# A change to a kernel

A Trainium2 kernel in raw Bass. Each change is traced through the code before it is run; then its result is given, and at the end why.

## The inputs

From the reference program:

~~~python
kernel_name = 'mk_lm_tower_d1_tok_ids768_r4_295233'
~~~

The reference program's inputs, by name, type and shape:

~~~text
x: int32 [32, 256]
mask_BS_i1_0: int32 [32, 256]
L0_tok_emb_word: float32 [8000, 192]
L0_tok_emb_pos: float32 [1024, 192]
L0_tok_emb_ln_s: float32 [192]
L0_tok_emb_ln_b: float32 [192]
L0_tok_Wq: float32 [4, 192, 192]
L0_tok_bq: float32 [4, 192]
L0_tok_Wk: float32 [4, 192, 192]
L0_tok_bk: float32 [4, 192]
L0_tok_Wv: float32 [4, 192, 192]
L0_tok_bv: float32 [4, 192]
L0_tok_Wo: float32 [4, 192, 192]
L0_tok_bo: float32 [4, 192]
L0_tok_ln1_s: float32 [4, 192]
L0_tok_ln1_b: float32 [4, 192]
L0_tok_W1: float32 [4, 192, 768]
L0_tok_b1: float32 [4, 768]
L0_tok_W2: float32 [4, 768, 192]
L0_tok_b2: float32 [4, 192]
L0_tok_ln2_s: float32 [4, 192]
L0_tok_ln2_b: float32 [4, 192]
L0_attn_W_attn: float32 [192, 576]
L0_attn_b_attn: float32 [576]
L0_attn_W_proj: float32 [192, 192]
L0_attn_b_proj: float32 [192]
L0_ffn_gate_weight: float32 [16, 192]
L0_ffn_Wg: float32 [16, 768, 192]
L0_ffn_Wu: float32 [16, 768, 192]
L0_ffn_Wd: float32 [16, 192, 768]
L0_ffn_Ws_g: float32 [384, 192]
L0_ffn_Ws_u: float32 [384, 192]
L0_ffn_Ws_d: float32 [192, 384]
~~~

## The kernel

This version passes the check below. Parts that the changes do not touch are left out, as marked.

~~~python
import numpy as np
import concourse.bass as bass
from concourse import mybir
from collections import namedtuple
from contextlib import ExitStack
F32 = mybir.dt.float32
BF16 = mybir.dt.bfloat16
I32 = mybir.dt.int32
ALU = mybir.AluOpType
ACT = mybir.ActivationFunctionType
AX = mybir.AxisListType.X
P = 128
D = 192
DC = 96
NH = 12
DH = 16
S = 256
W = 64
T = S // P
FF = 768
FC = FF // P
FS = 384
FSC = FS // P
E = 16
NST = 2
SLOTS = 6
STK = P
D64 = 64
SIG0 = D + D64
XROW = SIG0 + E
NEG_BAND = -1.0e30
NEG_KEY = -1.0e30
M_FLOOR = -4.0e9
SCALE = 0.25
ST = (0, 1)
BAND_COLS = [(0, 0, 192), (192, 64, 192)]
CAUSAL_Q = [(0, 0, 128), (128, 0, 256)]
CAUSAL_K = [(0, 0, 256), (256, 128, 128)]
SCOLS = 384
# ... lines 40 to 43 left out
MASK_LINKS = 1
# ... lines 45 to 48 left out
FIRST_LINKS = 15
EMBED_AHEAD = 2
NPAIR = 3
UP_BEGIN = (0, 1, 2)
# ... lines 53 to 58 stand in the diff
        m = np.zeros((P, SCOLS), np.float32)
        for t, (c, f0, w) in enumerate(ranges):
# ... lines 61 to 71 left out
    far = cols(BAND_COLS, lambda a, b: np.where((np.abs(a // W - b // W) <= 1) & (np.abs(a - b) > W), -NEG_BAND, 0.0))
# ... lines 73 to 78 left out
    rope = np.zeros((P, T, 3, DH), np.float32)
# ... lines 80 to 87 left out
    before = same & (r[:, None] < r[None, :])
# ... lines 89 to 99 left out
def wait_apart(eng, sem, value, held, held_value):
    eng.lower_val(value)
    eng.wait_ge(held, held_value)
    eng.wait_ge(sem, value)
# ... lines 104 to 120 left out
        self.sem = {k: [sems(f"{tag}_{k}{s}") for s in ST] for k in counts}
        sems.lift([x for k in lifted for x in self.sem[k]])
    def value(self, key, it, k=None):
        n = self.n[key]
        return it * n + ((n if k is None else k) + (key in self.lifted))
    def wait(self, eng, key, s, it, k=None):
        assert k != 0 or key in self.lifted, key
        eng.wait_ge(self.sem[key][s], self.value(key, it, k))
    def wait_apart(self, eng, key, s, it, k, held, held_value):
        wait_apart(eng, self.sem[key][s], self.value(key, it, k), held, held_value)
    def inc(self, ins, key, s):
        ins.then_inc(self.sem[key][s], 16 if key in ("h_in", "am_in", "h_st", "x_st", "y_st", "s_st", "xp", "mr", "mT", "r_in") else 1)
def build(nc, a, out, B, L, V):
    ctx = ExitStack()
    with ctx:
        N = B * S
        NT = N // P
        PAIRS = B // NST
        NIT = L * PAIRS
        CAP = N // E * 2
        hbuf = nc.dram_tensor("hbuf", [(L + 1) * N + NST * S, D], F32, kind="Internal").ap()
        xs = nc.dram_tensor("xs", [N, XROW], F32, kind="Internal").ap()
        sd = nc.dram_tensor("sd", [E, N], F32, kind="Internal").ap()
        am_d = nc.dram_tensor("am_d", [B + NST, SCOLS], F32, kind="Internal").ap()
        ids_d = nc.dram_tensor("ids_d", [E, CAP], I32, kind="Internal").ap()
        tower(nc, a, hbuf, am_d, xs, sd, out, B, L, V)
        route(nc, a, xs, sd, ids_d, out, N, CAP)
def tower(nc, a, hbuf, am_d, xs, sd, out, B, L, V):
    N = B * S
    NT = N // P
    PAIRS = B // NST
    NIT = L * PAIRS
    with ExitStack() as ctx:
        sb = lambda name, shape, dt: ctx.enter_context(nc.sbuf_tensor(name, shape, dt))
        sbs = lambda name, shape, dt: [sb(f"{name}{s}", shape, dt) for s in ST]
        sem = Semaphores(nc)
        banks = [ctx.enter_context(nc.psum_tensor(f"banks{s}", [P, 4, 512], F32)) for s in ST]
        bank = [[banks[s][:, i, :] for i in range(4)] for s in ST]
# ... lines 159 to 168 left out
        eye = sb("eye", [P, P], F32)
        eyeb = sb("eyeb", [P, P], BF16)
        maskf = sb("maskf", [P, 4, SCOLS], F32)
# ... lines 172 to 180 stand in the diff
        hcur = sbs("hcur", [P, T, D], F32)
        hTa = sbs("hTa", [DC + 1, 2, S], F32)
        hT = sbs("hT", [DC + 1, 2, S], F32)
        nT = sbs("nT", [P, 2, S], F32)
        qk = sbs("qk", [P, T, 2, NH, DH], F32)
# ... lines 186 to 196 left out
        NPT = 8
        pT = sbs("pT", [P, NPT, SCOLS], F32)
        amb = sbs("amb", [P, SCOLS], F32)
        mseq = sbs("mseq", [P, SCOLS], BF16)
# ... lines 201 to 204 left out
        h1 = sbs("h1", [P, T, D], F32)
        hout = sbs("hout", [P, T, D], F32)
        stt = sbs("stt", [P, T, 6], F32)
        mv = sbs("mv", [P, T, 2], F32)
        ve = sbs("ve", [P, T], F32)
# ... lines 210 to 218 stand in the diff
        est = sbs("est", [P, T, 6], F32)
        emv = sbs("emv", [P, T, 2], F32)
# ... lines 221 to 224 left out
        PADW = S + 2 * W
        mi = sb("mi", [B, S], I32)
        mw = [sb("mw0", [B, PADW], F32), sb("mw1", [B, PADW], F32)]
# ... lines 228 to 231 left out
        sT = sbs("sT", [E, S], F32)
        w_qk, w_v, w_back, w_ffn = sem("w_qk"), sem("w_v"), sem("w_back"), sem("w_ffn")
# ... lines 234 to 239 stand in the diff
            h_in=16, r_in=16, hT_ps=1, hT=1, qk_ps=2, v_ps=1, qk=2, v=1, stk=1, xp=32,
            qh=2, sc1=NH, mx=NH // 2, m=1, mr=16, mT=16, sc2=NH, p=NH, pv=NH, ot=1, otT_ps=2, att=1,
            aT_ps=1, aT=1, wo_ps=1, var1=1, rstd1=1, h1=1, h1T_ps=1, h1T=1)
# ... lines 243 to 249 stand in the diff
        flat_tok = lambda x: x[:].rearrange("p t d -> p (t d)")
        flat_pT = lambda s: pT[s][:].rearrange("p a b -> p (a b)")
        def pe_transposes(src, dst):
# ... lines 253 to 275 left out
        def pe_v(ph, pe, V):
            s = V.s
            dst = bank[s][0]
# ... lines 279 to 285 left out
        def pe_mask(ph, dst, mask):
            part = lambda x: x[:, 0:SCOLS]
            if ph is not tok:
                part = lambda x: x[:, 0:SCOLS].rearrange("p (x c) -> p x c", c=P)[:, 0:3:2, :]
            nc.tensor.matmul(part(dst), eyeb[:], part(mask), start=True, stop=ph is not tok)
        def pe_scores1(ph, pe, F, K, h, masks, qcols, causal):
# ... lines 292 to 296 left out
            if h == 0 and K:
                ph.wait(pe, "y" if causal else "r2", K.s, K.it, 0)
# ... lines 299 to 302 left out
            dst = bank[s][h % 4]
            pe_mask(ph, dst, maskb[:, masks, :])
            for t, (c0, f0, w) in enumerate(qcols):
                last = nc.tensor.matmul(dst[:, c0:c0 + w], qT[s][:, h, t * P:(t + 1) * P],
# ... lines 307 to 328 stand in the diff
            if g == 0:
                ph.wait(pe, "v", s, K.it)
            if g == 2 and ph is not tok:
                ph.wait(pe, "sT", s, K.it, 0)
            ph.wait(pe, "p", s, K.it, 4 * g + 4)
            dst = bank[s][2 + g // 2]
# ... lines 335 to 373 left out
        def up_bank(s, f):
# ... lines 375 to 502 left out
        def act_top(ph, act, G):
            s = G.s
            ph.wait(act, "xp", s, G.it, 0)
            for t in range(T):
                ph.wait(act, "qk_ps", s, G.it, t + 1)
                ph.inc(nc.scalar.activation(stack[s][:, t].rearrange("p s h (m d) -> p (s h) m d", d=DH)[:, :, 0, :],
                                            bank[s][1 + t][:, 0:2 * D].rearrange("p (x d) -> p x d", d=DH), ACT.Copy,
                                            scale=live[:, bass.ds(G.pair * (NST * T) + s * T + t, 1)]), "qh", s)
        def act_qk(ph, act, G):
            s = G.s
            for t in range(T):
                ph.wait(act, "qk_ps", s, G.it, t + 1)
                ph.inc(nc.scalar.copy(qk[s][:, t].rearrange("p s h d -> p (s h d)"), bank[s][1 + t][:, 0:2 * D]), "qk", s)
        def act_probabilities(ph, act, K):
            s = K.s
            for h in range(NH):
# ... lines 519 to 525 stand in the diff
            ph.inc(nc.scalar.copy(oT[s][:, 2 * S:3 * S], bank[s][3][:, 0:S]), "ot", s)
        def act_hidden(ph, act, G):
            ph.wait(act, "hT_ps", G.s, G.it)
            ph.inc(nc.scalar.copy(hTa[G.s][0:DC], bank[G.s][0][0:DC, :]), "hT", G.s)
# ... lines 530 to 598 left out
        class Chain:
# ... lines 600 to 606 left out
            def inc(self, ins):
                self.k += 1
                ins.then_inc(self.ph.sem[self.key][self.s], 1)
            def wait(self):
                self.dve.wait_ge(self.ph.sem[self.key][self.s], self.base + self.k)
            def wait_apart(self, held, held_value):
                wait_apart(self.dve, self.ph.sem[self.key][self.s], self.base + self.k, held, held_value)
            def end(self):
                assert self.k == self.ph.n[self.key], (self.key, self.k)
# ... lines 616 to 675 left out
        def dve_split(ph, dve, ch, F):
            s = F.s
            flat = lambda x: x[:].rearrange("p t s h d -> p (t s h) d")
            top = stack[s][:].rearrange("p t s h (m d) -> p (t s h) m d", d=DH)[:, :, 0, :]
# ... lines 680 to 695 left out
        def dve_row_max(ph, dve, F, p, qcols):
            s = F.s
            ph.wait(dve, "sc1", s, F.it, 2 * p + 2)
            src, at = banks[s][:, 2 * (p % 2):2 * (p % 2) + 2, :], slice(2 * p, 2 * p + 2)
# ... lines 700 to 777 left out
        def vector_token(ph, dve, G, V, F, K, B, X=None):
# ... lines 779 to 914 left out
            ph.inc(nc.gpsimd.tensor_tensor(mseq[s][:], maskf[:, 1, :], amb[s][:], ALU.add), "ms", s)
# ... lines 916 to 931 left out
        def pool_token(ph, pool, G, V, F, K, B, X=None):
# ... lines 933 to 952 left out
        def sp_maxima(ph, sp, F, held, held_value):
            s = F.s
            ph.wait_apart(sp, "m", s, F.it, None, held, held_value)
            sp.wait_ge(held, held_value)
            ph.inc(sp.dma_start_transpose(mrT[s][:], mrow[s][:].rearrange("p t c -> p (t c)")), "mr", s)
            ph.wait_apart(sp, "mr", s, F.it, None, held, held_value)
            sp.wait_ge(held, held_value)
            ph.inc(sp.dma_start(qkT[s][DC + 1:DC + 3, 0:NH, :], mrT[s][0:2 * NH].rearrange("p t c -> p (t c)")), "mT", s)
        def turn(s, it, pair, layer):
            return Turn(s, it, pair, (layer + 1) * 16, (layer + 1) * 16, (layer + 1) * 32, (layer + 1) * 64)
        def embed_turn(s, it):
            return Turn(s, it, None, None, None, None, None)
        def token_layers(eng, half_of, embeds=False):
            X = lambda s, it: (embed_turn(s, it + EMBED_AHEAD),) if embeds else ()
# ... lines 967 to 979 left out
        def two_halves(eng, half_of, l, i, X=lambda s, it: ()):
# ... lines 981 to 1014 left out
        def first_dve(dve):
            n = [0]
            def link(ins):
                n[0] += 1
                ins.then_inc(first, 1)
                dve.wait_ge(first, n[0])
            dve.wait_ge(ids_in, 16)
            nc.vector.memset(ids[:, NT:], 0)
            link(nc.vector.tensor_copy(idf[:], ids_raw[:]))
# ... lines 1024 to 1032 stand in the diff
                width = PADW - sh
                nc.vector.tensor_copy(mw[1 - src][:, width:PADW], mw[src][:, width:PADW])
                link(nc.vector.tensor_tensor(mw[1 - src][:, 0:width], mw[src][:, 0:width],
                                             mw[src][:, sh:sh + width], ALU.max))
                src = 1 - src
# ... lines 1038 to 1040 left out
            for s in ST:
                nc.vector.memset(vaug[s][:], 0.0)
                nc.vector.memset(mrow[s][:], 0.0)
                nc.vector.memset(stack[s][:, :, :, :, DC:], 0.0).then_inc(kb_ok, 1)
            dve.wait_ge(kb_ok, 2)
            for s in ST:
                nc.vector.memset(vaug[s][:, :, :, DH:DH + 1], 1.0)
                nc.vector.memset(stack[s][:, :, 0, :, DC:DC + 1], 1.0)
                nc.vector.memset(stack[s][:, :, 1, :, DC + 1:DC + 3], -1.0).then_inc(c_ok, 1)
            nc.vector.memset(ve[0][:], 1.0).then_inc(c_ok, 1)
            nc.vector.memset(ve[1][:], 1.0).then_inc(c_ok, 1)
            for s in ST:
                nc.vector.memset(hTa[s][DC:DC + 1], 1.0)
                nc.vector.memset(hT[s][DC:DC + 1], 1.0)
# ... lines 1055 to 1095 stand in the diff
                def load_am(pair, s):
                    tok.inc(sp.dma_start(amb[s][:], am_d[bass.ds(pair * NST + s, 1), :].to_broadcast([P, SCOLS])), "am_in", s)
                def first_rows(s):
                    sp.wait_ge(tok.sem["h_in"][s], 16)
                    for r in (0, (L + 1) * N):
                        rows = hbuf[r + s * S:r + (s + 1) * S, :]
# ... lines 1102 to 1137 stand in the diff
                    sp.dma_start(wqk[:], a["wqkv"][bass.ds(l, 1), :, :, 0:2 * D].rearrange("o p c n -> (o p) c n")).then_inc(w_qk, 16)
                def load_v(l):
                    sp.dma_start(wv[:], a["wqkv"][bass.ds(l, 1), :, :, 2 * D:3 * D].rearrange("o p c n -> (o p) c n")).then_inc(w_v, 16)
                def load_back(l):
                    sp.dma_start(wo[:], a["wo"][bass.ds(l, 1)].rearrange("o p c n -> (o p) c n")).then_inc(w_back, 16)
                    sp.dma_start(vec[:], a["vec"][bass.ds(l, 1), 4 * D:7 * D].to_broadcast([P, 3 * D])).then_inc(w_back, 16)
                def load_ffn(l):
                    for dst, key in ((w1, "w1"), (w2, "w2")):
                        sp.dma_start(dst[:], a[key][bass.ds(l, 1)].rearrange("o p c n -> (o p) c n")).then_inc(w_ffn, 16)
                    sp.dma_start(vec2[:], a["vec"][bass.ds(l, 1), 7 * D:9 * D].to_broadcast([P, 2 * D])).then_inc(w_ffn, 16)
                    sp.dma_start(b1[:], a["b1"][bass.ds(l, 1)].rearrange("o p n -> (o p) n")).then_inc(w_ffn, 16)
                def half(G, V, F, K, B, load=None, embedded=False, X=None):
                    if F:
# ... lines 1151 to 1191 stand in the diff
                    two(PAIRS - 3, next_qk)
                    half(new(0, it + 2, 0), turn(1, it + 1, n + 1, l), turn(0, it + 1, -1, l), turn(1, it, n, l),
                         turn(0, it, n, l), next_v)
                    half(new(1, it + 2, 0), new(0, it + 2, 0), turn(1, it + 1, -1, l), turn(0, it + 1, n + 1, l),
                         turn(1, it, n, l))
                    half(new(0, it + 3, 1), new(1, it + 2, 0), new(0, it + 2, 0), turn(1, it + 1, n + 1, l),
                         turn(0, it + 1, n + 1, l), next_back)
                    half(new(1, it + 3, 1), new(0, it + 3, 1), new(1, it + 2, 0), new(0, it + 2, 0),
# ... lines 1200 to 1219 stand in the diff
                layer(L - 1, True)
                sp.wait_ge(w_qk, 16 * (L + 1))
# ... lines 1222 to 1224 left out
                for s in ST:
                    sp.wait_ge(gathered[s], 16 * T * (PAIRS - s))
                    sp.wait_ge(z_out[s], 16 * (PAIRS + 1))
# ... lines 1228 to 1230 left out
                    sp.wait_ge(tok.sem["am_in"][s], 16 * (NIT + 1))
# ... lines 1232 to 1235 left out
            def _(pool):
                nc.gpsimd.memset(half[:], -0.5).then_inc(half_ok, 1)
                pool.wait_ge(ids_ok, 1)
# ... lines 1239 to 1246 left out
                pool.wait_ge(c_ok, 9)
# ... lines 1248 to 1250 left out
                token_layers(act, scalar_token)
# ... lines 1252 to 1267 stand in the diff
            common, tb=2, x0=1, var0=1, rstd0=1, lg_ps=1, ex=1, sig=1, sh_ps=FC, sg=3, sh=3, sT_ps=1, sT=1,
            dn_ps=1, y=1, x_st=16, s_st=16, y_st=16, nl=2, nm=1, sl=CAUSAL_STACK_LINKS, fl=MAX_LINKS, bl=CAUSAL_BACK_LINKS,
# ... lines 1270 to 1272 left out
        with nc.Block() as block:
            @block.sync
            def _(sp):
                sp.dma_start(gw[:], a["gw"]).then_inc(c_in, 16)
                def load_h(i, s):
                    rows = hbuf[bass.ds(i * (NST * S) + (L * N + s * S), S), :]
                    car.inc(sp.dma_start(hcur[s][:], rows.rearrange("(t p) d -> p t d", p=P)), "h_in", s)
                def sync_half(ph, sp, G, V, F, K, B):
                    if F:
# ... lines 1282 to 1309 stand in the diff
                for s in ST:
# ... lines 1311 to 1317 left out
            def _(pool):
                for s in ST:
                    input_rstd(car, pool, s, 0)
# ... lines 1321 to 1338 stand in the diff
    LEN = N // SEG
    NBLK = LEN // P
    NTILE = SEG * NBLK
    G = CAP // P
    HALF = 512
    NHALF = CAP // HALF
    y_out = out.rearrange("b s d -> (b s) d")
    U = (0, 1)
    with ExitStack() as ctx:
        sem = Semaphores(nc)
# ... lines 1349 to 1351 left out
        before = sel("before", [P, P], F32)
# ... lines 1353 to 1378 left out
        sb = lambda name, shape, dt: ctx.enter_context(nc.sbuf_tensor("exp_" + name, shape, dt))
        eye = sb("eye_x", [P, P], F32)
        wg = [sb(f"wg{u}", [P, 2, FF], F32) for u in U]
        wu = [sb(f"wu{u}", [P, 2, FF], F32) for u in U]
# ... lines 1383 to 1385 left out
        xT = sb("xT", [P, 2, CAP], F32)
        hid = sb("hid", [P, NHALF, FC, HALF], F32)
        sg = [sb(f"sg{u}", [P, HALF], F32) for u in U]
        yb = [sb(f"yb{u}", [P, G, D], F32) for u in U]
        ps_x = [ctx.enter_context(nc.psum_tensor(f"ps_x{i}", [P, 512], F32)) for i in range(2)]
        ps_g = [ctx.enter_context(nc.psum_tensor(f"ps_g{i}", [P, 512], F32)) for i in range(2)]
        ps_u = [ctx.enter_context(nc.psum_tensor(f"ps_u{i}", [P, 512], F32)) for i in range(2)]
        ps_y = [ctx.enter_context(nc.psum_tensor(f"ps_y{i}", [P, 512], F32)) for i in range(2)]
        eye_in = sem("x_eye")
# ... lines 1395 to 1406 stand in the diff
            sem("s_tab"), sem("s_thr0"), sem("s_cand"), sem("s_cnt"), sem("s_tot"), sem("s_flag"), sem("s_thr"))
# ... lines 1408 to 1412 left out
        sem.lift([thr_ok, y_ok, hid_ok, sg_ok] + idp_ok + idi_ok + ids_st)
        block = ctx.enter_context(nc.Block())
        @block.sync
        def _(sp):
            sp.dma_start(sc[:], sd.rearrange("e (s n) -> (e s) n", n=LEN)).then_inc(tab_in, 16)
            for dst, key in ((same, "c_same"), (before, "c_before"), (bits, "c_bits"), (iota, "c_iota"),
                             (partc, "c_part"), (tilec, "c_tile"), (strip, "c_strip")):
                sp.dma_start(dst[:], a[key]).then_inc(tab_in, 16)
            sp.dma_start(eye[:], a["c_eye"]).then_inc(eye_in, 16)
            def weights(e, u):
                one = bass.ds(e, 1)
                for dst, key in ((wg, "ewg"), (wu, "ewu"), (wd, "ewd")):
                    sp.dma_start(dst[u][:], a[key][one].rearrange("o p c n -> (o p) c n")).then_inc(w_in[u], 16)
            def keep_ids(j, u):
                sp.wait_ge(idi_ok[u], j + 2)
                dst = ids_d[bass.ds(j * 2 + u, 1), :].rearrange("o (h l) -> (o h) l", l=32)
# ... lines 1429 to 1474 left out
        def _(act):
            def read_xT(e):
                for k in range(1, NX, 2):
                    act.wait_ge(xT_ps, e * NX + k + 1)
                    nc.scalar.copy(xT[:, :, k * 2 * P:(k + 1) * 2 * P], ps_x[k % 2][:].rearrange("p (c n) -> p c n", c=2)
                                   ).then_inc(xT_s, 1)
            def gates(e):
# ... lines 1482 to 1488 stand in the diff
                    gates(i * 2 + u)
# ... lines 1490 to 1494 left out
        def _(dve):
# ... lines 1496 to 1548 left out
            def table_step(j, u, k):
# ... lines 1550 to 1563 left out
                if k == 3:
                    dve.wait_ge(oc[u], j * 2 + 2)
                    nc.vector.tensor_scalar(oh_lo[u][:, :, 0, :], oh_lo[u][:, :, 0, :], partc[:], None,
                                            ALU.mult).then_inc(oh_ok[u], 1)
            def read_strips(j, u):
# ... lines 1569 to 1571 left out
                nc.vector.scalar_tensor_tensor(out=ids_s[u][:], in0=ps_id[u][:, 32:64], scalar=float(P),
                                               in1=ids_f[u][:], op0=ALU.mult, op1=ALU.add).then_inc(strip_ok[u], 1)
# ... lines 1574 to 1577 left out
            def read_xT(e, listed=None):
                for k in range(0, NX, 2):
                    dve.wait_ge(xT_ps, e * NX + k + 1)
                    nc.vector.tensor_copy(xT[:, :, k * 2 * P:(k + 1) * 2 * P],
                                          ps_x[k % 2][:].rearrange("p (c n) -> p c n", c=2)).then_inc(xT_v, 1)
                    if k == 0 and listed is not None:
                        read_ids(*listed)
            def hidden(e):
# ... lines 1586 to 1592 stand in the diff
                    dve.wait_ge(y_ps, e * NX + k + 1)
# ... lines 1594 to 1597 left out
                    last.then_inc(y_ok, 1)
# ... lines 1599 to 1630 left out
        def _(pe):
# ... lines 1632 to 1643 left out
            pe.wait_ge(eye_in, 16)
            nf = max(NBLK // 4, 1)
            for w in range(2):
                for c in range(nf):
# ... lines 1648 to 1650 left out
                    for j in range(min(4, NBLK)):
                        blk = c * 4 + j
                        last = nc.tensor.transpose(ps_tr[k % 2][:, j * P:(j + 1) * P],
                                                   hilo[:, w, blk * P:(blk + 1) * P], eye[:])
                    last.then_inc(tr_ok, 1)
# ... lines 1656 to 1661 stand in the diff
                    if k >= 2:
                        pe.wait_ge(xT_s if k % 2 else xT_v, e * (NX // 2) + k // 2)
# ... lines 1664 to 1668 left out
                    last.then_inc(xT_ps, 1)
            def gate_up(i, u):
                e = i * 2 + u
# ... lines 1672 to 1704 stand in the diff
                pe.wait_ge(hi_ok[u], j + 1)
# ... lines 1706 to 1715 left out
            def down(i, u, listed=True):
# ... lines 1717 to 1719 left out
                pe.wait_ge(hid_ok, e * NF + (NF + 1))
                for k in range(NX):
                    pe.wait_ge(y_ok, e * NX + max(k, 1))
                    for j in range(2):
                        g = 2 * k + j
                        n0, o = g * P // HALF, g * P % HALF
# ... lines 1726 to 1748 left out
def kernel(**inputs):
# ... lines 1750 to 1752 left out
    tok = {k[len("L0_tok_"):]: v for k, v in g.items() if k.startswith("L0_tok_")}
    B = g["x"].shape[0]
    L = tok["Wq"].shape[0]
    V = tok["emb_word"].shape[0]
# ... lines 1757 to 1791 left out
~~~

## The check

Each version is built for the chip and then run in the instruction-level simulator with its race detector on. The run must end, and the outputs must be finite and agree with the reference within bounds. A version can fail by a data race, a semaphore race, a deadlock, NaN or inf, wrong values, a read of memory that it has not written, or a refusal by the build. The simulator fills memory that was never written with NaN and refuses most reads of bytes that still belong to an earlier tile.

## Change 1, to the kernel above

~~~diff
--- before.py
+++ after.py
@@ -53,6 +53,8 @@
 UP_REST = (3, 4, 5)
 Turn = namedtuple("Turn", "s it pair wqk wv wb wf")
 PROD = (6, 10, 13)
+WRITTEN = {6: (7, 8, 9), 10: (11,)}
+WRITTEN_HEADS = (7, 8, 9, 11)
 LEAD = 2
 def constants():
     def cols(ranges, fn):
@@ -172,9 +174,7 @@
         maskb = sb("maskb", [P, 4, SCOLS], BF16)
         far = sb("far", [P, SCOLS + T], F32)
         rope = sb("rope", [P, T, 3, DH], F32)
-        kb_i = sb("kb_i", [P, NT], I32)
         kb = sb("kb", [P, NT + T], F32)
-        amc = sb("amc", [P, NT], F32)
         live = sb("live", [P, NT + T], F32)
         amp = sb("amp", [P, NT], F32)
         half = sb("half", [P, T], F32)
@@ -210,9 +210,10 @@
         rstd = sbs("rstd", [P, T], F32)
         shift = sbs("shift", [P, T], F32)
         zero = sb("zero", [P, 1], F32)
-        ids_raw = sb("ids_raw", [P, NT], I32)
-        idf = sb("idf", [P, NT], F32)
-        neg = sb("neg", [P, NT], F32)
+        ids_raw = sb("ids_raw", [B, S], I32)
+        idf = sb("idf", [B, S], F32)
+        neg = sb("neg", [B, S], F32)
+        keepf = sb("keepf", [B, S], F32)
         ids = sb("ids", [P, NT + T], I32)
         pos = sb("pos", [P, T, D], F32)
         lnw = sb("lnw", [P, 2 * D], F32)
@@ -234,6 +235,10 @@
         c_in, c_ok, kb_ok, half_ok = sem("c_in"), sem("c_ok"), sem("kb_ok"), sem("half_ok")
         ids_in, row_in, mask_in, am_st, ids_ok, first = (sem("ids_in"), sem("row_in"), sem("mask_in"), sem("am_st"), sem("ids_ok"),
                                                          sem("first"))
+        eye_in, ids_ps, cols_ps = sem("eye_in"), sem("ids_ps"), sem("cols_ps")
+        by_column = lambda x: x.rearrange("p (b t) -> p t b", t=T)
+        ids_cols, keep_cols, am_cols = (x.rearrange("p (t b) -> p t b", t=T) for x in (
+            bank[1][3][:, 0:NT], bank[1][2][:, 0:NT], bank[1][2][:, NT:2 * NT]))
         first_in, gathered, z_ok, z_out, now_ok = [[sem(f"{key}{s}") for s in ST] for key in (
             "first_in", "gathered", "z_ok", "z_out", "now_ok")]
         common = dict(
@@ -243,7 +248,7 @@
         ctx.callback(sem.close)
         layer_sems = Semaphores(nc)
         tok = Phase(layer_sems, dict(
-            common, tb=2, am_in=16, ms=1, ml=MASK_LINKS, hb2=1, w1_ps=FC, g=FC, w2_ps=1, r2=1, var2=1, rstd2=1, h2=1,
+            common, tb=2, am_in=16, ms=1, wm=len(WRITTEN_HEADS), ml=MASK_LINKS, hb2=1, w1_ps=FC, g=FC, w2_ps=1, r2=1, var2=1, rstd2=1, h2=1,
             h_st=16, sl=TOK_STACK_LINKS, fl=MAX_LINKS, bl=TOK_BACK_LINKS, b2=FFN_LINKS), "t",
             ("h1", "h1T", "r2", "h_st", "xp", "tb"))
         em = Phase(layer_sems, dict(el=EMBED_LINKS, var=1, rstd=1), "e", ())
@@ -307,22 +312,29 @@
                                         kT[s][:, h, f0:f0 + w], start=False,
                                         stop=(t == T - 1), skip_group_check=ph is not tok)
             ph.inc(last, "sc1", s)
+        def keys_bank(ph, s, h):
+            return bank[s][(0, 1, 3)[h % 3] if ph is tok else h % 2]
         def pe_scores2(ph, pe, K, V, h, kcols):
             s = K.s
+            written = ph is tok and h in WRITTEN_HEADS
+            ahead = 3 if ph is tok else 2
             if h == 1 and V:
                 ph.wait(pe, "qk", V.s, V.it)
             if h == 0:
                 ph.wait(pe, "mT", s, K.it)
             if h == 0 and ph is tok:
                 ph.wait(pe, "ms", s, K.it)
-            if h >= 2:
-                ph.wait(pe, "p", s, K.it, h - 1)
-            dst = bank[s][h % 2]
-            pe_mask(ph, dst, mseq[s] if ph is tok else maskb[:, 3, :])
+            dst = keys_bank(ph, s, h)
+            if written:
+                ph.wait(pe, "wm", s, K.it, WRITTEN_HEADS.index(h) + 1)
+            elif h >= ahead:
+                ph.wait(pe, "p", s, K.it, h + 1 - ahead)
+            if not written:
+                pe_mask(ph, dst, mseq[s] if ph is tok else maskb[:, 3, :])
             for t, (c0, f0, w) in enumerate(kcols):
                 last = nc.tensor.matmul(dst[:, c0:c0 + w], kT[s][:, h, t * P:(t + 1) * P],
                                         qT[s][:, h, f0:f0 + w], start=False,
-                                        stop=(t == T - 1), skip_group_check=ph is not tok)
+                                        stop=(t == T - 1), skip_group_check=ph is not tok or written)
             ph.inc(last, "sc2", s)
         def pe_products(ph, pe, K, g, kcols):
             s = K.s
@@ -519,7 +531,10 @@
                 ph.wait(act, "sc2", s, K.it, h + 1)
                 if h >= NPT:
                     ph.wait(act, "pv", s, K.it, h - NPT + 1)
-                ph.inc(nc.scalar.activation(pT[s][:, h % NPT, :], bank[s][h % 2][:, 0:SCOLS], ACT.Exp, scale=SCALE), "p", s)
+                ph.inc(nc.scalar.activation(pT[s][:, h % NPT, :], keys_bank(ph, s, h)[:, 0:SCOLS], ACT.Exp, scale=SCALE), "p", s)
+                for later in WRITTEN.get(h, ()) if ph is tok else ():
+                    ph.wait(act, "p", s, K.it, later - 2)
+                    ph.inc(nc.scalar.copy(keys_bank(ph, s, later)[:, 0:SCOLS], mseq[s][:]), "wm", s)
             ph.wait(act, "pv", s, K.it, 8)
             nc.scalar.copy(oT[s][:, 0:2 * S], bank[s][2][:])
             ph.wait(act, "pv", s, K.it)
@@ -1024,9 +1039,11 @@
             link(nc.vector.tensor_scalar(neg[:], idf[:], 0.0, float(V), ALU.is_lt, ALU.mult))
             link(nc.vector.tensor_tensor(idf[:], idf[:], neg[:], ALU.add))
             link(nc.vector.tensor_scalar(idf[:], idf[:], 0.0, float(V - 1), ALU.max, ALU.min))
-            nc.vector.tensor_copy(ids[:, 0:NT], idf[:]).then_inc(ids_ok, 1)
+            dve.wait_ge(ids_ps, 1)
+            nc.vector.tensor_copy(by_column(ids[:, 0:NT]), ids_cols).then_inc(ids_ok, 1)
             link(nc.vector.memset(mw[0][:], 0.0))
             dve.wait_ge(mask_in, 16)
+            nc.vector.tensor_scalar(keepf[:], mi[:], 0, None, ALU.is_gt)
             link(nc.vector.tensor_scalar(mw[0][:, W:W + S], mi[:], 0, None, ALU.is_gt))
             src = 0
             for sh in (1, 2, 4, 8, 16, 32, 64):
@@ -1055,41 +1072,38 @@
             nc.vector.memset(zero[:], 0.0)
             nc.vector.memset(rstd[0][:], 1.0).then_inc(c_ok, 1)
             dve.wait_ge(row_in, 32)
-        def setup_dve(dve):
-            dve.wait_ge(c_in, 16 * 7)
+        def keys_dve(dve):
+            dve.wait_ge(cols_ps, 1)
+            nc.vector.memset(live[:, NT:], 1.0)
+            nc.vector.tensor_scalar(by_column(live[:, 0:NT]), am_cols, -1.0, 1.0, ALU.mult, ALU.add)
+            nc.vector.tensor_copy(by_column(amp[:]), am_cols)
+            nc.vector.memset(kb[:, NT:], 0.0).then_inc(c_ok, 1)
+            nc.vector.tensor_scalar(by_column(kb[:, 0:NT]), keep_cols, -NEG_KEY, NEG_KEY, ALU.mult, ALU.add).then_inc(c_ok, 1)
+        def masks_dve(dve):
+            dve.wait_ge(eye_in, 16)
             nc.vector.tensor_copy(eyeb[:], eye[:]).then_inc(c_ok, 1)
+            dve.wait_ge(c_in, 16 * 3)
+            dve.wait_ge(c_ok, 7)
+            nc.vector.tensor_tensor(by_column(amp[:]), by_column(amp[:]), far[:, SCOLS:].unsqueeze(2).to_broadcast([P, T, NT // T]), ALU.mult)
             nc.vector.tensor_copy(maskb[:], maskf[:]).then_inc(c_ok, 1)
-            nc.vector.memset(kb[:, NT:], 0.0).then_inc(c_ok, 1)
-            nc.vector.tensor_scalar(kb[:, 0:NT], kb_i[:], 0, -NEG_KEY, ALU.is_gt, ALU.mult).then_inc(kb_ok, 1)
-            nc.vector.memset(live[:, NT:], 1.0)
-            nc.vector.tensor_scalar(live[:, 0:NT], amc[:], -1.0, 1.0, ALU.mult, ALU.add)
-            nc.vector.tensor_tensor(amp[:].rearrange("p (b t) -> p b t", t=T), amc[:].rearrange("p (b t) -> p b t", t=T),
-                                    far[:, SCOLS:].unsqueeze(1).to_broadcast([P, NT // T, T]), ALU.mult)
-            dve.wait_ge(kb_ok, 3)
-            nc.vector.tensor_scalar(kb[:, 0:NT], kb[:, 0:NT], NEG_KEY, None, ALU.add).then_inc(c_ok, 1)
             dve.wait_ge(c_ok, 9)
         with nc.Block() as block:
             @block.sync
             def _(sp):
-                sp.dma_start(ids_raw[:], a["x"].rearrange("b (t p) -> p (b t)", p=P), allow_slow_non_contiguous=True).then_inc(ids_in, 16)
+                sp.dma_start(ids_raw[:], a["x"]).then_inc(ids_in, 16)
+                sp.dma_start(eye[:], a["c_eye"]).then_inc(eye_in, 16)
                 sp.dma_start(mi[:], a["mask"]).then_inc(mask_in, 16)
                 sp.dma_start(pos[:], a["emb_pos"].rearrange("(t p) d -> p t d", p=P)).then_inc(row_in, 16)
                 sp.dma_start(lnw[:], a["emb_ln"].to_broadcast([P, 2 * D])).then_inc(row_in, 16)
-                sp.dma_start(eye[:], a["c_eye"]).then_inc(c_in, 16)
-                sp.dma_start(maskf[:], a["c_masks"].rearrange("m p c -> p m c")).then_inc(c_in, 16)
-                sp.dma_start(far[:], a["c_far"]).then_inc(c_in, 16)
-                sp.dma_start(rope[:], a["c_rope"]).then_inc(c_in, 16)
-                sp.dma_start(kb_i[:], a["mask"].rearrange("b (t p) -> p (b t)", p=P), allow_slow_non_contiguous=True).then_inc(c_in, 16)
-                def set_up():
+                def constants_in():
+                    sp.dma_start(maskf[:], a["c_masks"].rearrange("m p c -> p m c")).then_inc(c_in, 16)
+                    sp.dma_start(far[:], a["c_far"]).then_inc(c_in, 16)
+                    sp.dma_start(rope[:], a["c_rope"]).then_inc(c_in, 16)
+                def windows_out():
                     sp.wait_ge(first, FIRST_LINKS)
                     for c, f0, w in BAND_COLS:
                         sp.dma_start(am_d[0:B, c:c + w], mw[0][:, f0:f0 + w]).then_inc(am_st, 16)
                         sp.dma_start(am_d[B:B + NST, c:c + w], mw[0][0:NST, f0:f0 + w]).then_inc(am_st, 16)
-                    sp.wait_ge(am_st, 64)
-                    for t in range(T):
-                        c = BAND_COLS[t][0] + t * P - BAND_COLS[t][1]
-                        sp.dma_start(amc[:].rearrange("p (b t) -> p b t", t=T)[:, :, t], am_d[0:B, c:c + P].rearrange("b p -> p b"),
-                                     allow_slow_non_contiguous=True).then_inc(c_in, 16)
                 def load_h(it_in, s):
                     rows = hbuf[bass.ds(it_in * (NST * S) + s * S, S), :]
                     tok.inc(sp.dma_start(hcur[s][:], rows.rearrange("(t p) d -> p t d", p=P)), "h_in", s)
@@ -1102,36 +1116,36 @@
                         sp.dma_start(rows.rearrange("(t p) d -> p t d", p=P), hcur[s][:]).then_inc(z_out[s], 16)
                 def store_rows(X):
                     s = X.s
-                    wait_apart(sp, z_ok[s], X.it, c_in, 112)
+                    wait_apart(sp, z_ok[s], X.it, c_in, 48)
                     rows = hbuf[bass.ds(X.it * (NST * S) + s * S, S), :]
                     sp.dma_start(rows.rearrange("(t p) d -> p t d", p=P), ring[s][:]).then_inc(z_out[s], 16)
                 def load_hidden(G, embedded):
-                    tok.wait_apart(sp, "hT_ps", G.s, G.it, None, c_in, 112)
+                    tok.wait_apart(sp, "hT_ps", G.s, G.it, None, c_in, 48)
                     if embedded:
-                        wait_apart(sp, z_out[G.s], G.it * 16 + 48, c_in, 112)
+                        wait_apart(sp, z_out[G.s], G.it * 16 + 48, c_in, 48)
                     load_h(G.it + 1, G.s)
                 def load_residual(F):
                     s = F.s
-                    tok.wait_apart(sp, "h1", s, F.it, 0, c_in, 112)
+                    tok.wait_apart(sp, "h1", s, F.it, 0, c_in, 48)
                     rows = hbuf[bass.ds(F.it * (NST * S) + s * S, S), :]
                     tok.inc(sp.dma_start(resid[s][:], rows.rearrange("(t p) d -> p t d", p=P)), "r_in", s)
                 def transposes(V, K):
                     s = V.s
                     if K:
                         sp.lower_val(tok.value("sc2", K.it))
-                    tok.wait_apart(sp, "stk", s, V.it, None, c_in, 112)
+                    tok.wait_apart(sp, "stk", s, V.it, None, c_in, 48)
                     if K:
                         tok.wait(sp, "sc2", K.s, K.it)
-                    sp.wait_ge(c_in, 112)
+                    sp.wait_ge(c_in, 48)
                     for t in range(T):
                         tok.inc(sp.dma_start_transpose(qkT[s][:, :, t * P:(t + 1) * P],
                                                        stack[s][:, t].rearrange("p w h k -> p (w h k)")), "xp", s)
                 def load_masks(F):
-                    tok.wait_apart(sp, "ms", F.s, F.it, None, c_in, 112)
+                    tok.wait_apart(sp, "ms", F.s, F.it, None, c_in, 48)
                     load_am(F.pair + 1, F.s)
                 def store(B):
                     s = B.s
-                    tok.wait_apart(sp, "h2", s, B.it, None, c_in, 112)
+                    tok.wait_apart(sp, "h2", s, B.it, None, c_in, 48)
                     rows = hbuf[bass.ds((B.it + PAIRS) * (NST * S) + s * S, S), :]
                     tok.inc(sp.dma_start(rows.rearrange("(t p) d -> p t d", p=P), hout[s][:]), "h_st", s)
                 def load_qk(l):
@@ -1151,41 +1165,41 @@
                         load_residual(F)
                     if V:
                         transposes(V, K)
+                    if X:
+                        store_rows(X)
                     if G:
                         load_hidden(G, embedded)
                     if F:
-                        sp_maxima(tok, sp, F, c_in, 112)
+                        sp_maxima(tok, sp, F, c_in, 48)
                         load_masks(F)
-                    if X:
-                        store_rows(X)
                     if load:
                         load()
                     if B:
                         store(B)
                 X = lambda s, it: embed_turn(s, it + EMBED_AHEAD)
                 def layer(l, last, embeds=False):
-                    def two(i, load=None, embedded=False, embed=False):
+                    def two(i, load=None, embedded=False, embed=False, last_rows=False):
                         it = l * PAIRS + i
                         half(turn(0, it + 2, i + 2, l), turn(1, it + 1, i + 1, l), turn(0, it + 1, i + 1, l),
-                             turn(1, it, i, l), turn(0, it, i, l), None, embedded, X(0, it + 2) if embed else None)
+                             turn(1, it, i, l), turn(0, it, i, l), None, embedded, X(1, it + 1) if embed else None)
                         half(turn(1, it + 2, i + 2, l), turn(0, it + 2, i + 2, l), turn(1, it + 1, i + 1, l),
-                             turn(0, it + 1, i + 1, l), turn(1, it, i, l), load, embedded, X(1, it + 2) if embed else None)
+                             turn(0, it + 1, i + 1, l), turn(1, it, i, l), load, embedded,
+                             X(0, it + 2) if embed and not last_rows else None)
                     n, it = PAIRS - 2, l * PAIRS + (PAIRS - 2)
                     new = lambda s, it, pair: None if last else turn(s, it, pair, l + 1)
                     def next_qk():
-                        tok.wait_apart(sp, "qk", 1, it + 1, None, c_in, 112)
+                        tok.wait_apart(sp, "qk", 1, it + 1, None, c_in, 48)
                         load_qk(l + 1)
                     def next_v():
-                        tok.wait_apart(sp, "v", 1, it + 1, None, c_in, 112)
+                        tok.wait_apart(sp, "v", 1, it + 1, None, c_in, 48)
                         load_v(l + 1)
                     def next_back():
-                        tok.wait_apart(sp, "hb2", 1, it + 1, None, c_in, 112)
+                        tok.wait_apart(sp, "hb2", 1, it + 1, None, c_in, 48)
                         load_back(l + 1)
                     if embeds:
                         with sp.Fori(0, PAIRS - 2 - EMBED_AHEAD) as i:
                             two(i, None, True, True)
-                        for i in range(PAIRS - 2 - EMBED_AHEAD, PAIRS - 3):
-                            two(i, None, True)
+                        two(PAIRS - 2 - EMBED_AHEAD, None, True, True, True)
                     else:
                         with sp.Fori(0, PAIRS - 3) as i:
                             two(i)
@@ -1200,20 +1214,20 @@
                          turn(1, it + 1, n + 1, l))
                     load_ffn(l + 1)
                 load_qk(0)
+                constants_in()
                 load_v(0)
-                set_up()
+                windows_out()
+                for s in ST:
+                    first_rows(s)
+                sp.wait_ge(am_st, 64)
                 for s in ST:
                     load_am(0, s)
                 for s in ST:
-                    first_rows(s)
-                for s in ST:
                     store_rows(embed_turn(s, 1))
-                load_back(0)
-                load_ffn(0)
-                half(turn(0, 0, 0, 0), None, None, None, None, None, True, X(0, 0))
-                half(turn(1, 0, 0, 0), turn(0, 0, 0, 0), None, None, None, None, True, X(1, 0))
-                half(turn(0, 1, 1, 0), turn(1, 0, 0, 0), turn(0, 0, 0, 0), None, None, None, True, X(0, 1))
-                half(turn(1, 1, 1, 0), turn(0, 1, 1, 0), turn(1, 0, 0, 0), turn(0, 0, 0, 0), None, None, True, X(1, 1))
+                half(turn(0, 0, 0, 0), None, None, None, None, None, True)
+                half(turn(1, 0, 0, 0), turn(0, 0, 0, 0), None, None, None, lambda: load_back(0), True, X(0, 0))
+                half(turn(0, 1, 1, 0), turn(1, 0, 0, 0), turn(0, 0, 0, 0), None, None, lambda: load_ffn(0), True, X(1, 0))
+                half(turn(1, 1, 1, 0), turn(0, 1, 1, 0), turn(1, 0, 0, 0), turn(0, 0, 0, 0), None, None, True, X(0, 1))
                 layer(0, False, True)
                 with sp.Fori(1, L - 1) as l:
                     layer(l, False)
@@ -1252,16 +1266,27 @@
             @block.vector
             def _(dve):
                 first_dve(dve)
+                keys_dve(dve)
                 for it in range(2):
                     ec = [embed_moments(dve, embed_turn(s, it)) for s in ST]
                     for s in ST:
                         embed_normalise(dve, embed_turn(s, it), ec[s])
                     if it == 0:
-                        setup_dve(dve)
+                        masks_dve(dve)
                 token_layers(dve, vector_token, True)
             @block.tensor
             def _(pe):
-                pe.wait_ge(c_ok, 9)
+                pe.wait_ge(eye_in, 16)
+                pe.wait_ge(first, 4)
+                for t in range(T):
+                    last = nc.tensor.transpose(ids_cols[:, t, :], idf[:, t * P:(t + 1) * P], eye[0:B, 0:B])
+                last.then_inc(ids_ps, 1)
+                pe.wait_ge(first, FIRST_LINKS)
+                for src, dst in ((keepf, keep_cols), (mw[0], am_cols)):
+                    for t in range(T):
+                        last = nc.tensor.transpose(dst[:, t, :], src[:, t * P:(t + 1) * P], eye[0:B, 0:B])
+                last.then_inc(cols_ps, 1)
+                pe.wait_ge(c_ok, 7)
                 token_layers(pe, tensor_token)
         layer_sems.close()
         car = Phase(sem, dict(
@@ -1282,28 +1307,28 @@
                         s = F.s
                         ph.wait(sp, "x0", s, F.it)
                         load_h(F.it + 1, s)
-                        ph.wait_apart(sp, "h1", s, F.it, 0, c_in, 16 * 8)
+                        ph.wait_apart(sp, "h1", s, F.it, 0, c_in, 64)
                         rows = hbuf[bass.ds(F.it * (NST * S) + (L * N + s * S), S), :]
                         ph.inc(sp.dma_start(resid[s][:], rows.rearrange("(t p) d -> p t d", p=P)), "r_in", s)
                     if V:
                         s = V.s
                         if K:
                             sp.lower_val(ph.value("sc2", K.it))
-                        ph.wait_apart(sp, "stk", s, V.it, None, c_in, 16 * 8)
+                        ph.wait_apart(sp, "stk", s, V.it, None, c_in, 64)
                         if K:
                             ph.wait(sp, "sc2", K.s, K.it)
-                        sp.wait_ge(c_in, 16 * 8)
+                        sp.wait_ge(c_in, 64)
                         for t in range(T):
                             ph.inc(sp.dma_start_transpose(qkT[s][:, :, t * P:(t + 1) * P],
                                                           stack[s][:, t].rearrange("p w h k -> p (w h k)")), "xp", s)
                     if F:
-                        sp_maxima(ph, sp, F, c_in, 16 * 8)
+                        sp_maxima(ph, sp, F, c_in, 64)
                     if B:
                         s = B.s
                         rows = bass.ds(B.it * (NST * S) + s * S, S)
                         ph.wait(sp, "sig", s, B.it)
                         ph.inc(sp.dma_start(xs[rows, :].rearrange("(t p) d -> p t d", p=P), xr[s][:]), "x_st", s)
-                        ph.wait_apart(sp, "sT", s, B.it, None, c_in, 16 * 8)
+                        ph.wait_apart(sp, "sT", s, B.it, None, c_in, 64)
                         ph.inc(sp.dma_start(sd[:, rows], sT[s][:]), "s_st", s)
                         ph.wait(sp, "y", s, B.it)
                         ph.inc(sp.dma_start(y_out[rows, :].rearrange("(t p) d -> p t d", p=P), att[s][:]), "y_st", s)
@@ -1321,18 +1346,18 @@
                 causal_layer(pool, pool_causal, car)
             @block.scalar
             def _(act):
-                act.wait_ge(c_in, 16 * 8)
+                act.wait_ge(c_in, 64)
                 causal_layer(act, scalar_causal, car)
             @block.vector
             def _(dve):
-                dve.wait_ge(c_in, 16 * 8)
+                dve.wait_ge(c_in, 64)
                 for s in ST:
                     input_norm_begin(car, dve, Turn(s, 0, 0, None, None, None, None))
                     input_norm_end(car, dve, Turn(s, 0, 0, None, None, None, None))
                 causal_layer(dve, vector_causal, car)
             @block.tensor
             def _(pe):
-                pe.wait_ge(c_in, 16 * 8)
+                pe.wait_ge(c_in, 64)
                 causal_layer(pe, tensor_causal, car)
 def route(nc, a, xs, sd, ids_d, out, N, CAP):
     SEG = P // E
@@ -1395,12 +1420,14 @@
         w_in = [sem(f"x_w{u}") for u in U]
         i_in = [sem(f"x_i{u}") for u in U]
         g_in = [sem(f"x_g{u}") for u in U]
-        xT_ps, xT_v, xT_s, g_ps, u_ps, top_ps, sg_ok, hid_ok, y_ps, y_ok = (sem("x_xTp"), sem("x_xTv"), sem("x_xTs"), sem("x_gp"), sem("x_up"), sem("x_top"),
+        xT_ps, xT_v, xT_s, g_ps, u_ps, top_ps, low_ps, sg_ok, hid_ok, y_ps, y_ok = (sem("x_xTp"), sem("x_xTv"), sem("x_xTs"), sem("x_gp"), sem("x_up"), sem("x_top"), sem("x_low"),
                                                                 sem("x_sg"), sem("x_hid"), sem("x_yp"), sem("x_y"))
         y_st = sem("x_yst")
         NX = G // 2
         NF = NHALF * FC
         ps_cnt, ps_tr = ps_x[0], ps_g
+        gate_bank, up_bank = [ps_x[0]] + ps_g, [ps_x[1]] + ps_u
+        LAST_X = NF - 3
         ps_id = [x[:, 2 * D:2 * D + 64] for x in ps_y]
         ps_sum = [x[0:32, 2 * D + 64:2 * D + 96] for x in ps_y]
         tab_in, thr0, cand_ok, cnt_ok, tot_ok, flag_ok, thr_ok = (
@@ -1482,7 +1509,7 @@
                 for k in range(NF):
                     act.wait_ge(g_ps, e * NF + k + 1)
                     act.wait_ge(hid_ok, e * NF + max(k, 1))
-                    nc.scalar.activation(sg[k % 2][:], ps_g[k % 2][:], ACT.Silu).then_inc(sg_ok, 1)
+                    nc.scalar.activation(sg[k % 2][:], gate_bank[k % 3][:], ACT.Silu).then_inc(sg_ok, 1)
             read_xT(0)
             with act.Fori(0, E // 2 - 1) as i:
                 for u in U:
@@ -1586,7 +1613,7 @@
                 for k in range(NF):
                     dve.wait_ge(sg_ok, e * NF + k + 2)
                     dve.wait_ge(u_ps, e * NF + k + 1)
-                    nc.vector.tensor_tensor(hid[:, k // FC, k % FC, :], sg[k % 2][:], ps_u[k % 2][:], ALU.mult
+                    nc.vector.tensor_tensor(hid[:, k // FC, k % FC, :], sg[k % 2][:], up_bank[k % 3][:], ALU.mult
                                             ).then_inc(hid_ok, 1)
             def weigh(e, u, table=None):
                 for k in range(NX):
@@ -1656,6 +1683,8 @@
             def transposes(i, u, listed=None):
                 e = i * 2 + u
                 pe.wait_ge(g_in[u], i * (16 * G) + 16 * G)
+                if not (isinstance(e, int) and e == 0):
+                    pe.wait_ge(hid_ok, (e - 1) * NF + (LAST_X + 2))
                 for k in range(NX):
                     if k == 2 and listed is not None:
                         ids_sum(*listed)
@@ -1672,33 +1701,30 @@
                 pe.wait_ge(xT_v, (e + 1) * (NX // 2))
                 pe.wait_ge(xT_s, (e + 1) * (NX // 2))
                 pe.wait_ge(w_in[u], i * 48 + 48)
-                def piece(n, c, top, start, stop):
-                    k = n // 2
+                def piece(w, dst, k, c, rows, start, stop):
                     n0, f = (k // FC) * HALF, k % FC
-                    if start:
-                        pe.wait_ge(hid_ok if n % 2 else sg_ok, e * NF + max(k, 1))
-                    if not top and c == 0:
-                        pe.wait_ge(top_ps, e * (2 * NF) + n + 1)
-                    w, dst = ((wu, ps_u) if n % 2 else (wg, ps_g))
-                    rows = slice(0, D64) if top else slice(D64, P)
-                    last = nc.tensor.matmul(dst[k % 2][:], w[u][rows, c, f * P:(f + 1) * P],
-                                            xT[rows, c, n0:n0 + HALF], start=start, stop=stop)
-                    if top and c == 1 - n % 2:
-                        last.then_inc(top_ps, 1)
-                    if stop:
-                        last.then_inc(u_ps if n % 2 else g_ps, 1)
-                for k in range(NF + 1):
-                    if k < NF:
-                        piece(2 * k, 0, True, True, False)
+                    return nc.tensor.matmul(dst[k % 3][:], w[u][rows, c, f * P:(f + 1) * P], xT[rows, c, n0:n0 + HALF],
+                                            start=start, stop=stop)
+                top, low = slice(0, D64), slice(D64, P)
+                def begin(k):
+                    pe.wait_ge(sg_ok, e * NF + max(k - 1, 1))
+                    piece(wg, gate_bank, k, 0, top, True, False)
+                    pe.wait_ge(hid_ok, e * NF + max(k - 1, 1))
+                    piece(wu, up_bank, k, 0, low, True, False)
+                def middle(k):
+                    piece(wg, gate_bank, k, 1, top, False, False).then_inc(top_ps, 1)
+                    piece(wu, up_bank, k, 1, low, False, False).then_inc(low_ps, 1)
+                def end(k):
+                    pe.wait_ge(low_ps, e * NF + (k + 1))
+                    piece(wu, up_bank, k, 0, top, False, True).then_inc(u_ps, 1)
+                    pe.wait_ge(top_ps, e * NF + (k + 1))
+                    piece(wg, gate_bank, k, 0, low, False, True).then_inc(g_ps, 1)
+                for k in range(NF):
+                    begin(k)
                     if k > 0:
-                        piece(2 * k - 1, 0, False, False, False)
-                    if k < NF:
-                        piece(2 * k, 1, True, False, False)
-                    if k > 0:
-                        piece(2 * k - 1, 1, False, False, True)
-                    if k < NF:
-                        piece(2 * k + 1, 0, True, True, False)
-                        piece(2 * k, 0, False, False, True)
+                        end(k - 1)
+                    middle(k)
+                end(NF - 1)
             def ids(j, u):
                 pe.wait_ge(y_ok, (j * 2 + (u - 2)) * NX + 1 if not isinstance(j, int) or j else 1)
                 pe.wait_ge(oh_ok[u], j + 1)
~~~

### Trace

1. Inventory, in diff order.
- `WRITTEN` and `WRITTEN_HEADS`: token heads 7, 8, 9 and 11.
- `kb_i` and `amc` are dropped. `ids_raw`, `idf`, `neg` become [B, S], and `keepf` is new.
- New semaphores `eye_in`, `ids_ps`, `cols_ps`; views in `bank[1][3]` and `bank[1][2]`; new phase count `wm=4`.
- `keys_bank`, `pe_scores2`, `act_probabilities`: three banks (0, 1, 3), with masks of some heads copied by ScalarE.
- `first_dve`, `keys_dve`, `masks_dve`: ids and key columns come through PE transposes.
- `c_in` thresholds go 112 to 48, and 128 to 64.
- SP order: `store_rows` moves, and first weight loads come later.
- PE prologue; PE waits `c_ok` 7 instead of 9.
- Route: `low_ps`, three gate banks and three up banks that include `ps_x`, a new wait in `transposes`, and `begin/middle/end`.

2. Bank rotation. Heads 0..11 use banks 0,1,3,0,1,3,0,1,3,0,1,3. Ordinary head 3 waits `p` 1 (head 0 read); head 6 waits 4 (head 3); head 10 waits 8 (head 7, bank 1). At head 6 ScalarE writes head 7 after `p` 5 (head 4, bank 1), head 8 after 6 (head 5, bank 3), head 9 after 7 (head 6, bank 0). At head 10 it writes head 11 after `p` 9 (head 8, bank 3). PE waits `wm` 1, 2, 3, 4 of the turn, matching increment order on ScalarE's FIFO. Each reuse is separated.

3. Does `start=False` add onto the ScalarE data? The Trainium skill's PSUM page says ScalarE writes leave the written bits alone, so the bits must be set already. Heads 4, 5 and 6 ran `pe_mask` with `start=True` over columns 0:384 in banks 1, 3 and 0, setting all 384. Bank 3 keeps them for head 11, because head 8 used no start. Products 0 and 1 use bank 2. Product 2 uses bank 3 but waits `p` 12. The copied `mseq` is the operand `eyeb` would have multiplied, and the output view is fp32. The sum is the same.

4. Is bank 3 free at head 2? Its scores1 users (heads 3, 7, 11) are read before the row maxima, and head 0 waits `mT`. `act_top` reads banks 1 and 2, guarded at head 1. `up_bank` and some PE interleaving are left out. The visible `r2` wait at scores1 covers the previous turn of the slot K. Nothing printed puts another user in this bank 3 between the row maxima and head 2.

5. Can the copies deadlock? ScalarE at head 6 needs only its own `p` 7. PE reaches head 6 on `p` 4. Products 0 wait `p` 4, and `pv` 1 is needed by ScalarE only at head 8. At head 10 ScalarE needs `sc2` 11; PE's head 10 needs `p` 8. Head 11 then needs `wm` 4, issued after head 10's exp. No cycle. The last `mseq` read precedes `wm` 4, hence head 11's `sc2`. Pool's guard before the overwrite is left out, but any guard on completed scores2 still covers the new reader.

6. Ids. Links 1 to 4 on `first` are copy, negative test, add, clamp. PE waits `first` 4 and `eye_in` 16. It transposes [B,128] into [128,B] at `ids_cols[:, t, :]`; DVE waits `ids_ps` and writes through `(b t)->t b`, column 2b+t, the old `(b t)` order. DVE proceeds to `mw` only after this, and PE needs nothing further from it, so no cycle.

7. Keys and windows. `keepf` is written after `mask_in`, before a later link on the same queue, and PE waits `first` 15. That count is unchanged, since `keepf` adds no link. For t=1 the old DRAM column was 192+128-64=256, i.e. window index 128; the new source `mw[0][:, 128:256]` is the same. `kb` is keep*1e30-1e30: 0 or -1e30, as before. `keep_cols` and `am_cols` occupy 0:NT and NT:2NT of one bank, and DVE reads after `cols_ps`.

8. Count of `c_ok`: the s-loop gives 2, `ve` 2, `rstd` 1, so 5. `keys_dve` makes 7, `masks_dve` 9. `amp` is multiplied in place after a wait for 7, which follows its first write in DVE order. That also answers the skill's warning that DVE's drain does not protect a same-engine read. PE resumes at 7, after the last DVE read of bank 2.

9. Does PE read `eyeb` or `maskb` too early at 7? Their printed users are the masks in scores1 and scores2. Scores1 needs transposed stacks (`xp`), which follow `stk`, and that stack work is in DVE's token layers, entered after DVE's wait for 9. The `stk` producer is in left-out lines, though DVE's `dve_split` handles `stack`. Pool also waits 9. The early hidden transposes need only `eye`, guarded by `eye_in`. The question closes through `dve.wait_ge(c_ok, 9)`.

10. `c_in`: masks, far, rope make 48; `gw` makes 64. The windows are readable after `am_st` 64, four DMAs, before `load_am`. The `eye` load has its own semaphore.

11. Row stores. `z_out` per slot is 32 from `first_rows`, 48 after embed 1. Load for G.it=0 needs 48. Half 2 stores embed 2 of slot 0; half 3 stores embed 2 of slot 1, then loads slot 0 with 64 available. Half 4 stores embed 3 of slot 0, and loads slot 1 with 64. In `two(0)`, G=(0,2) needs 80: issued in half 4. The next store is (1,3), before G=(1,2) needs 80. The loop ends at i=PAIRS-5 with embed PAIRS-1 of slot 0; the extra `two` stores embed PAIRS-1 of slot 1 only. The total is PAIRS+1 per slot, matching the final wait. Each store trails its DVE embedding by a half, and DVE's next use of that slot is two halves after the first, so SP reaches the store without needing later DVE work.

12. Weight loads. `load_back(0)` comes in half 2; the first K turn is half 4. `load_ffn(0)` comes in half 3; the first B turn is half 5. The lambdas occupy the `load` position.

13. Route banks. NF is a multiple of 6, so k%3 stays aligned between experts. `begin(3)` waits e*NF+2 on lifted counters: item 0 is read. `begin(1)` and `begin(2)` wait e*NF+1: all of the previous expert. `begin(0)` writes `ps_x` after both `xT` counts. Next transposes wait (e-1)*NF+NF-1 with lift 1, so item NF-3, the last in bank index 0, has been consumed by both engines.

14. Row tiles. The skill's PSUM page warns that different row tiles writing one bank collide. Gate: top, top, then low after `top_ps`. Up: low, low, then top after `low_ps`. Each count is NF per expert and `middle(k)` precedes `end(k)`. Gate terms are top c0, top c1, low c0; up terms are low c0, low c1, top c0, the same sets as before. `end(k-1)` is issued before `begin(k+1)`, so the counters cannot block. The tuple has eleven names and eleven semaphores.

15. Space. Four [B,S] tiles cost 4 KiB per partition less the dropped columns. The full total cannot be formed from the printed lines. PSUM does not grow.

16. Weighing. No printed line yields a fault. The riskiest new access is the accumulation onto ScalarE-written masks, closed by the `start=True` masks of heads 4 to 6 and `WRITTEN_HEADS.index(h) + 1`. What remains is PE's earlier start and the left-out users of bank 3. The forecast is a pass.

Verdict before the run: it passes the check (chance of passing: 80 in 100).

### Result

The version passed the check. It also gave the right result on a Trainium2 chip.

## Why change 1 passed

A near version failed with a data race:

~~~text
PsumBankConflict: PSUM bank conflict (core 0): PE WRITE(banks1) and the earlier DVE READ(banks1) both use PSUM bank 6, partitions 0-31, and nothing orders them: the earlier instruction is DVE instruction #71 and engine PE is only synchronized with DVE instructions through #69.
Prior Instruction I-3181 : DVE TensorTensor wait:S[c_in]>=48 out=[dt.float32@amp_set:[[64, 128], [1, 2], [2, 32]]] in=[dt.float32@banks1_set+1088:[[2048, 128], [1, 64]], dt.float32@far_set+384:[[386, 128], [1, 2], [0, 32]]] op=AluOpType.mult 
[cut]
~~~

From that version to this one:

~~~diff
--- before.py
+++ after.py
@@ -1077,4 +1077,5 @@
             nc.vector.memset(live[:, NT:], 1.0)
             nc.vector.tensor_scalar(by_column(live[:, 0:NT]), am_cols, -1.0, 1.0, ALU.mult, ALU.add)
+            nc.vector.tensor_copy(by_column(amp[:]), am_cols)
             nc.vector.memset(kb[:, NT:], 0.0).then_inc(c_ok, 1)
             nc.vector.tensor_scalar(by_column(kb[:, 0:NT]), keep_cols, -NEG_KEY, NEG_KEY, ALU.mult, ALU.add).then_inc(c_ok, 1)
@@ -1083,5 +1084,6 @@
             nc.vector.tensor_copy(eyeb[:], eye[:]).then_inc(c_ok, 1)
             dve.wait_ge(c_in, 16 * 3)
-            nc.vector.tensor_tensor(by_column(amp[:]), am_cols, far[:, SCOLS:].unsqueeze(2).to_broadcast([P, T, NT // T]), ALU.mult)
+            dve.wait_ge(c_ok, 7)
+            nc.vector.tensor_tensor(by_column(amp[:]), by_column(amp[:]), far[:, SCOLS:].unsqueeze(2).to_broadcast([P, T, NT // T]), ALU.mult)
             nc.vector.tensor_copy(maskb[:], maskf[:]).then_inc(c_ok, 1)
             dve.wait_ge(c_ok, 9)
~~~

The fragile place is the handover of `bank[1][2]`, which holds `keep_cols` and `am_cols`, from setup to the token layers. PE resumes on `pe.wait_ge(c_ok, 7)`. The printed DVE increments are five in `first_dve` and two in `keys_dve`, so the seventh is on the `tensor_scalar` that reads `keep_cols` into `kb`. That wait covers only DVE reads up to that instruction.

The near version still read `am_cols` in `masks_dve`, after the `eyeb` copy that raises the eighth increment. Its message fits: the read is DVE #71, PE is synchronized only through #69, and the bank is PSUM bank 6, in `banks1`. The embedding calls stand between `keys_dve` and `masks_dve`, so #69 need not be the instruction that carries the seventh increment; whatever it is, PE's ordering ends before the read. The cut message does not print the PE instruction; the QK projection into `bank[1][2]` is the likely writer.

Here `nc.vector.tensor_copy(by_column(amp[:]), am_cols)` takes the columns out ahead of the seventh increment. The later multiply reads SBUF only, behind `dve.wait_ge(c_ok, 7)`, which also orders it after the copy. The deciding rule is the Trainium skill's PSUM page: two engines must be kept apart per bank and quadrant, whatever the address. The message enforces the same rule.

The masks copied by ScalarE hold because heads 4, 5 and 6 leave the written bits set in banks 1, 3 and 0.

The trace in hindsight. The forecast was right. Step 8 decided it: it counted `c_ok` to 7 and noted that PE resumes "after the last DVE read of bank 2", which is the very order the near version broke. Step 16 ranked the ScalarE-written masks as the riskiest access, while the near run failed at the handover of step 8. Steps 4, 5 and 9 leaned on left-out lines: other users of bank 3, Pool's guard on `mseq`, and the producer of `stk`. Step 11's remark on DVE's next use of a slot also rests on unprinted code. The simulator pass settles these for the simulated run, and the correct chip result agrees.

To carry over. When a setup value is parked in a PSUM bank that a later phase reuses, and the other engine's wait is lowered, find the instruction carrying the awaited increment and check that every read of that bank comes no later than it; a later read must be ordered before the reuse some other way or, as here, take an SBUF copy.
